# A change to a kernel

A Trainium2 kernel in raw Bass. Each change is traced through the code before it is run; then its result is given, and at the end why.

## The inputs

From the reference program:

~~~python
kernel_name = 'mk_recurrent_d1_jaxref_r8_c19768'
_drawn_inputs = setup_inputs
def setup_inputs(seed: int=0):
    np.random.seed(seed)
    _w = jnp.asarray
    def _L0_attn_setup():
        import jax, jax.numpy as jnp
        import numpy as np
        B, S, E, H = (2, 256, 256, 16)
        NOPE, ROPE, VD = (128, 64, 128)
        QH = NOPE + ROPE
        LORA = 64
        ROPE_THETA = 10000.0
        EPS = 1e-06
        def _rope(xp, cos, sin):
            d2 = xp.shape[-1] // 2
            x1, x2 = (xp[..., :d2], xp[..., d2:])
            return jnp.concatenate([x1 * cos - x2 * sin, x2 * cos + x1 * sin], axis=-1)
        key = jax.random.key(seed)
        ks = jax.random.split(key, 5)
        sd = lambda n: 1.0 / np.sqrt(n)
        return {'x': jax.random.normal(ks[0], (B, S, E), jnp.float32), 'wq': jax.random.normal(ks[1], (E, H * QH), jnp.float32) * sd(E), 'wkv_a': jax.random.normal(ks[2], (E, LORA + ROPE), jnp.float32) * sd(E), 'wkv_b': jax.random.normal(ks[3], (LORA, H * (NOPE + VD)), jnp.float32) * sd(LORA), 'wo': jax.random.normal(ks[4], (H * VD, E), jnp.float32) * sd(H * VD), 'kv_norm_scale': jnp.ones((LORA,), jnp.float32)}
    _L0_attn_in = _L0_attn_setup()
    def _L0_ffn_setup():
        import jax, jax.numpy as jnp
        import numpy as np
        HIDDEN = 256
        INTER = 704
        B, S = (2, 256)
        def _ternary(key, shape):
            return jax.random.randint(key, shape, -1, 2).astype(jnp.float32)
        key = jax.random.key(seed)
        ks = jax.random.split(key, 7)
        x = jax.random.normal(ks[0], (B, S, HIDDEN), dtype=jnp.float32)
        gate_w = _ternary(ks[1], (INTER, HIDDEN))
        up_w = _ternary(ks[2], (INTER, HIDDEN))
        down_w = _ternary(ks[3], (HIDDEN, INTER))
        gate_s = jax.random.uniform(ks[4], (INTER,), minval=0.01, maxval=0.1, dtype=jnp.float32)
        up_s = jax.random.uniform(ks[5], (INTER,), minval=0.01, maxval=0.1, dtype=jnp.float32)
        down_s = jax.random.uniform(ks[6], (HIDDEN,), minval=0.01, maxval=0.1, dtype=jnp.float32)
        return {'x': x, 'gate_w': gate_w, 'up_w': up_w, 'down_w': down_w, 'gate_s': gate_s, 'up_s': up_s, 'down_s': down_s}
    _L0_ffn_in = _L0_ffn_setup()
    _d = {'L0_attn_x': _L0_attn_in['x'], 'L0_attn_wq': _L0_attn_in['wq'], 'L0_attn_wkv_a': _L0_attn_in['wkv_a'], 'L0_attn_wkv_b': _L0_attn_in['wkv_b'], 'L0_attn_wo': _L0_attn_in['wo'], 'L0_attn_kv_norm_scale': _L0_attn_in['kv_norm_scale'], 'L0_ffn_gate_w': _L0_ffn_in['gate_w'], 'L0_ffn_up_w': _L0_ffn_in['up_w'], 'L0_ffn_down_w': _L0_ffn_in['down_w'], 'L0_ffn_gate_s': _L0_ffn_in['gate_s'], 'L0_ffn_up_s': _L0_ffn_in['up_s'], 'L0_ffn_down_s': _L0_ffn_in['down_s']}
    _x0 = _d['L0_attn_x']
    _d['L0_attn_x'] = jax.random.normal(jax.random.fold_in(jax.random.key(seed), 1), (1, 2048, 256), dtype=_x0.dtype)
    del _x0
    return _d
def setup_inputs(seed=0):
    import zlib
    import numpy as np
    out = dict(_drawn_inputs(seed))
    spreads = {'L0_attn_kv_norm_scale': (1.0, 0.6)}
    factors = {'L0_ffn_up_s': 2.809}
    for name, (base, spread) in spreads.items():
        noise = np.random.default_rng([zlib.crc32(name.encode()), seed]).standard_normal(out[name].shape)
        drawn = base * np.exp(spread * noise) if base else spread * noise
        out[name] = jnp.asarray(drawn.astype(out[name].dtype))
    for name, factor in factors.items():
        out[name] = (out[name] * factor).astype(out[name].dtype)
    return out
~~~

## The kernel

This version passes the check below. Parts that the changes do not touch are left out, as marked.

~~~python
from contextlib import ExitStack
import concourse.bass as bass
import concourse.mybir as mybir
F32 = mybir.dt.float32
F32R = mybir.dt.float32r
F16 = mybir.dt.float16
BF16 = mybir.dt.bfloat16
ALU = mybir.AluOpType
ACT = mybir.ActivationFunctionType
AX = mybir.AxisListType
P = 128
S, E = 2048, 256
H, NOPE, ROPE, VD, LORA = 16, 128, 64, 128, 64
INTER = 704
# ... lines 15 to 17 left out
NT = S // P
KE = E // P
BANK = 512
BLK = BANK // P
NG = NT // BLK
PAIRS = H // 2
QW = 2 * (NOPE + ROPE)
KVW = 2 * (NOPE + VD)
IT = -(-INTER // P)
SBANKS = 5
VW = 2 * LORA + 1
HALF = NT // 2
LAG = 2
PU = 2 * HALF
NU = PAIRS * PU
W0 = HALF * P
W12 = (HALF + 1) * P
TILE_ORDER = [t for k in range(HALF) for t in (NT - 1 - k, k)]
def step_of(u):
    return u % PU // 2
# ... lines 38 to 49 left out
def banks(u, m):
    n1 = -(-width(u, 1) // BANK)
    return (range(0, 2), range(2, 2 + n1), range(2 + n1, SBANKS))[m]
SPLIT, BY_ACT, BY_DVE = "split", "act", "dve"
class Slots:
    def __init__(self, base=None):
        self.kinds, self.counts, self.at = [], [], {}
        self.count = dict(base or {"ready": 0, "hi": 0, "act": 0, "dve": 0})
    def add(self, name, kind):
        self.count["ready"] += 1
        if kind == SPLIT:
            self.count["hi"] += 1
# ... lines 62 to 65 left out
    def after(self, kind, name):
        return self.counts[self.at[name]][kind]
class Steps:
    def __init__(self, names):
        self.names = names
        self.index = {n: i + 1 for i, n in enumerate(names)}
    def after(self, name):
        return self.index[name]
# ... lines 74 to 79 left out
KIND.update({f"q{h}{g}": SPLIT for h in "AB" for g in range(NG)})
KIND.update({f"outT{q}": SPLIT for q in range(NG)})
KIND.update({f"outP{q}{h}": BY_DVE for q in range(NG) for h in "ab"})
FFN_UP = [("up", w, k, half) for w in range(2) for k in range(KE) for half in range(2)]
FFN_DOWN = [("down", i) for i in range(IT // 2)]
FFN_PREP = FFN_UP + FFN_DOWN
KIND.update({"up": SPLIT, "down": SPLIT})
JOBS_BEFORE = {3: ["outP2a", "outP2b"], 4: ["outT3"], 5: ["outP3a"], 6: ["outP3b"]}
JOBS_OWN = {0: ["qB2"], 1: ["qA1"], 2: ["qB1"], 7: ["wvo"], 8: ["outT0"], 11: ["outP0a", "outP0b"], 12: ["outT1"],
            13: ["outP1a", "outP1b"], 14: ["outT2"]}
JOBS_NEXT = {4: ["wqT"], 5: ["wkvT"], 6: ["wabs"], 7: ["qA3"], 8: ["qB3"], 9: ["qA0"], 10: ["qB0"], 15: ["qA2"]}
JOBS_FIRST = {0: ["qA2"]}
FFN_COUNT = {7: 1, 8: 1, 9: 2, 10: 2, 12: 1, 14: 2, 15: 2}
EARLY = {PU * PAIRS - 1: (0, 2), PU * PAIRS: (2, 4)}
OUT_LAST = {j: (name, PAIRS - 1) for j, name in ((0, "outT2"), (1, "outP2a"), (2, "outP2b"), (5, "outT3"), (7, "outP3a"), (8, "outP3b"))}
def jobs_at(u):
    pair, k = divmod(u, PU)
    jobs = []
    if 0 <= u < NU:
        last = pair == PAIRS - 1
        jobs += [(name, pair - 1) for name in JOBS_BEFORE.get(k, ())] if pair > 0 else [(name, pair) for name in JOBS_FIRST.get(k, ())]
        jobs += [(name, pair) for name in JOBS_OWN.get(k, ()) if (name, pair) not in OUT_LAST.values()]
        if last:
            done = sum(n for i, n in FFN_COUNT.items() if i < k)
            jobs += FFN_PREP[done:done + FFN_COUNT.get(k, 0)]
        else:
            jobs += [(name, pair + 1) for name in JOBS_NEXT.get(k, ())]
# ... lines 107 to 112 left out
for u in range(-1, NU):
# ... lines 114 to 116 left out
for name in OUT_LAST.values():
# ... lines 118 to 120 left out
def after(kind, name):
    return slots_of(name).after(kind, name)
GROUP_ORDER = (3, 0, 2, 1)
def rope(g):
    return [f"rope{g}.{i}" for i in range(3)]
def side(h, g):
    return [f"{h}{g}hi", f"{h}{g}lo"]
POOL_KEY = [[f"rms{n}"] + [f"kr{n}.{i}" for i in range(6)] for n in range(NG)]
POOL_W = ["wpe_hi", "wpe_lo", "wkvs"]
# ... lines 130 to 140 stand in the diff
    steps = [(name, pair) for name in POOL_OWN.get(k, ())]
    if last:
        steps += POOL_FFN.get(k, [])
# ... lines 144 to 150 stand in the diff
    return NG * pair + GROUP_ORDER.index(g)
def scores_through(u, m=2):
    return 3 * u + m + 1
def queries_free(head, g, pair):
    if pair == 0:
        return 0
    return scores_through((pair - 1) * PU + (PU // 2 if g in (3, 0) else PU) - 2 + head)
def mla_gated_ffn_kernel(nc, x, wq, wkv_a, wkv_b, wo, kv_scale, gate_w, up_w, down_w, gate_s, up_s,
                         down_s, cos_in, sin_in, cosT_in, sinT_in, out):
    with ExitStack() as ctx:
        def sem(name):
            return ctx.enter_context(nc.semaphore(name))
        def sb(name, shape, dt=F32, where=ctx):
            return where.enter_context(nc.sbuf_tensor(name, shape, dt))
        xT_hi = sb("xT_hi", [P, KE, S], F32R)
        xT_lo = sb("xT_lo", [P, KE, S], F32R)
        acc = sb("acc", [P, NT, E])
        ident = sb("ident", [P, P])
        attn = ExitStack()
        def ab(name, shape, dt=F32):
# ... lines 171 to 180 stand in the diff
        wqT = ab("wqT", [P, 2, KE, P])
        wkvs = ab("wkvs", [P, KVW])
        wkT = ab("wkT", [P, 2, LORA])
        wvT = ab("wvT", [P, 2, 2, P])
        wo_sb = ab("wo_sb", [P, 2, E])
        Q_hi, Q_lo = [[None, None], [None, None]], [[None, None], [None, None]]
        for part, groups in enumerate(("30", "21")):
            for head in range(2):
                Q_hi[head][part] = ab(f"Q{'AB'[head]}{groups}_hi", [P, 2, BANK], F32R)
                Q_lo[head][part] = ab(f"Q{'AB'[head]}{groups}_lo", [P, 2, BANK], F32R)
        K_hi, K_lo = ab("K_hi", [P, S], F32R), ab("K_lo", [P, S], F32R)
        def queries(q, head, g):
            i = GROUP_ORDER.index(g)
            return q[head][i // 2][:, i % 2, :]
# ... lines 195 to 201 left out
        kcat = ub("kcat", [P, NT, 2 * LORA])
        kn = ub("kn", [P, NT, LORA])
        cos_sb = ub("cos_sb", [P, NT, ROPE // 2])
        sin_sb = ub("sin_sb", [P, NT, ROPE // 2])
        sq = ub("sq", [P, BLK, LORA])
        krope_c = ub("krope_c", [P, NT, ROPE])
        krope_s = ub("krope_s", [P, NT, ROPE])
        krot = ub("krot", [P, NT, ROPE])
# ... lines 210 to 218 left out
        prob0 = ab("prob0", [P, 2, W0])
        prob12 = ab("prob12", [P, 2, W12])
        hl0 = ab("hl0", [P, 2, 2 * W0], F16)
        hl12 = ab("hl12", [P, 2, 2 * W12], F16)
        pT0 = ab("pT0", [P, 2, 2 * HALF, P], F16)
        pT12 = ab("pT12", [P, 2, 2 * (HALF + 1), P], F16)
        o_tiles = ab("o_tiles", [P, 2, BLK, P])
        oT_hi = ab("oT_hi", [P, BANK], F32R)
        oT_lo = ab("oT_lo", [P, BANK], F32R)
        v = ab("v", [P, NT, VW + 1], F16)
        ones = ab("ones", [P, 1])
        wvo_hi = ab("wvo_hi", [P, E], F32R)
        wvo_lo = ab("wvo_lo", [P, E], F32R)
        scale_sb = ab("scale_sb", [LORA, 1])
        mask = ab("mask", [P, P], BF16)
        identb = ab("identb", [P, P], BF16)
        part_max = ab("part_max", [P, 2, 2])
        neg_max = ab("neg_max", [P, 4])
        rinv = ab("rinv", [P, 2, 4])
# ... lines 238 to 243 left out
        up_scale = fb("up_scale", [P, 2, IT])
# ... lines 245 to 260 left out
        x_loaded = [sem(f"x_loaded{n}") for n in range(NG)]
        consts_loaded = sem("consts_loaded")
        tables_loaded = [sem(f"tables_loaded{g}") for g in range(NG)]
        wq_loaded, wkv_loaded, wo_loaded = sem("wq_loaded"), sem("wkv_loaded"), sem("wo_loaded")
        slot_ready, hi_done = sem("slot_ready"), sem("hi_done")
        act_freed, dve_freed = sem("act_freed"), sem("dve_freed")
        pool_done = sem("pool_done")
# ... lines 268 to 271 left out
        swapped, rope_b = sem("swapped"), sem("rope_b")
# ... lines 273 to 275 left out
        turned0, turned12 = [[sem(f"turned{m}_even"), sem(f"turned{m}_odd")] for m in ("0", "12")]
# ... lines 277 to 311 left out
        def _(sp):
            xv = x[0].rearrange("(t p) d -> p t d", p=P)
            for n in range(NG):
                sp.dma_start(acc[:, BLK * n:BLK * n + BLK, :], xv[:, BLK * n:BLK * n + BLK, :]).then_inc(x_loaded[n], 16)
            def load(pair):
                wqv = wq.rearrange("(k e) n -> e k n", k=KE)
                sp.dma_start(wq_sb[:], wqv[:, :, pair * QW:(pair + 1) * QW]).then_inc(wq_loaded, 16)
                sp.dma_start(wkvs[0:LORA, :], wkv_b[:, pair * KVW:(pair + 1) * KVW]).then_inc(wkv_loaded, 16)
            def load_wo(pair):
                wov = wo.rearrange("(h d) n -> d h n", d=VD)
                sp.dma_start(wo_sb[:], wov[:, pair * 2:pair * 2 + 2, :]).then_inc(wo_loaded, 16)
            def load_ffn():
                whole = INTER // P
                rest = INTER - whole * P
                sp.wait_ge(pool_done, POOL.after("down_zero"))
                for w, src in enumerate((gate_w, up_w)):
                    sp.dma_start(up_raw[:, w, 0:whole, :], src[0:whole * P, :].rearrange("(t p) e -> p t e", p=P)).then_inc(ffn_loaded, 16)
                    sp.dma_start(up_raw[0:rest, w, whole, :], src[whole * P:INTER, :]).then_inc(ffn_loaded, 16)
                for w, src in enumerate((gate_s, up_s)):
                    with nc.allow_non_contiguous_dma(reason="scales, one value to a partition"):
                        sp.dma_start(up_scale[:, w, 0:whole], src[0:whole * P].rearrange("(t p) -> p t", p=P)).then_inc(ffn_loaded, 16)
                        sp.dma_start(up_scale[0:rest, w, whole:whole + 1], src[whole * P:INTER].rearrange("(p o) -> p o", o=1)).then_inc(ffn_loaded, 16)
                sp.dma_start(down_raw[:, :, 0:INTER], down_w.rearrange("(k p) i -> p k i", p=P)).then_inc(ffn_loaded, 16)
                with nc.allow_non_contiguous_dma(reason="scales, one value to a partition"):
                    sp.dma_start(down_scale[:], down_s.rearrange("(k p) -> p k", p=P)).then_inc(ffn_loaded, 16)
            def load_tables(g):
                sp.dma_start(cosT[:, query_cols(g)], cosT_in[:, query_cols(g)]).then_inc(tables_loaded[g], 16)
                sp.dma_start(sinT[:, query_cols(g)], sinT_in[:, query_cols(g)]).then_inc(tables_loaded[g], 16)
            def swap(g, pair):
                half = ROPE // 2
                sp.wait_ge(hi_done, after("hi", (f"qB{g}", pair)))
                n = group_no(g, pair)
                if n >= 1:
                    before = GROUP_ORDER[(n - 1) % NG], (n - 1) // NG
# ... lines 346 to 352 stand in the diff
                    sp.wait_ge(pv_done, scores_through(u - 2, 0))
                sp.dma_start_transpose(pT0[:, u % 2], hl0[:, u % 2, :]).then_inc(turned0[u % 2], 16)
            def turn_rest(u):
                sp.wait_ge(lo_dve, u + 1)
                sp.wait_ge(pool_done, POOL.after(("rest", u)))
                if u >= 2:
                    sp.wait_ge(pv_done, scores_through(u - 2, 2))
                sp.dma_start_transpose(pT12[:, u % 2], hl12[:, u % 2, :]).then_inc(turned12[u % 2], 16)
            load(0)
            load_wo(0)
            for g in GROUP_ORDER[:2]:
                load_tables(g)
            for g in GROUP_ORDER[:2]:
                swap(g, 0)
            for g in GROUP_ORDER[2:]:
# ... lines 368 to 377 stand in the diff
                    sp.wait_ge(pool_done, POOL.after(("wpe_lo", pair)))
                    load(pair + 1)
                if pair < PAIRS - 1 and k == 8:
                    sp.wait_ge(slot_ready, after("ready", ("wvo", pair)))
                    load_wo(pair + 1)
                if pair == PAIRS - 1 and k == 4:
                    load_ffn()
            sp.wait_ge(pv_done, 3 * NU)
            sp.dma_start(x_in[:], xv).then_inc(x_again, 16)
            yv = out[0].rearrange("(t p) d -> p t d", p=P)
            for u in range(2 * NG):
                sp.wait_ge(y_done, u + 1)
                sp.dma_start(yv[:, 2 * u:2 * u + 2, :], y[:, u % 2]).then_inc(stored[u % 2], 16)
            for done in stored:
                sp.wait_ge(done, 16 * NG)
        @block.tensor
        def _(pe_eng):
# ... lines 395 to 416 left out
            def prep_job(name, pair):
                ps = slot((name, pair))
                if name == "wqT":
                    pe_eng.wait_ge(wq_loaded, 16 * (pair + 1))
                    for h in range(2):
                        for k in range(KE):
                            c = h * (NOPE + ROPE)
                            last = nc.tensor.transpose(ps[:, (h * KE + k) * P:(h * KE + k + 1) * P], wq_sb[:, k, c:c + NOPE], ident[:])
                elif name == "wkvT":
                    pe_eng.wait_ge(pool_done, POOL.after(("wkvs", pair)))
                    for i in range(4):
                        last = nc.tensor.transpose(ps[:, i * P:(i + 1) * P], wkvs[:, i * P:(i + 1) * P], ident[:])
                elif name == "wabs":
                    pe_eng.wait_ge(act_freed, after("act", ("wkvT", pair)))
                    for k in range(KE):
                        for h in range(2):
                            c = k * P + h * LORA
                            last = nc.tensor.matmul(ps[:, c:c + LORA], wqT[:, h, k, :], wkT[:, h, :], start=True, stop=True)
                else:
                    h, g = "AB".index(name[1]), int(name[2])
                    pe_eng.wait_ge(dve_freed, after("dve", ("wabs", pair)))
                    pe_eng.wait_ge(pool_done, POOL.after(("wpe_lo", pair)))
                    if pair == 0:
                        pe_eng.wait_ge(dve_freed, after("dve", ("xT", g, KE - 1)))
                    c = query_cols(g)
                    last = exact(ps, [(wc_hi[:, k, h, :], wc_lo[:, k, h, :], xT_hi[:, k, c], xT_lo[:, k, c]) for k in range(KE)])
                last.then_inc(slot_ready, 1)
            def out_job(name, pair):
                ps = slot((name, pair))
                if name == "wvo":
                    pe_eng.wait_ge(wo_loaded, 16 * (pair + 1))
                    for h in range(2):
                        last = nc.tensor.matmul(ps[:, 0:E], wvT[:, pair % 2, h, :], wo_sb[:, h, :], start=(h == 0), stop=(h == 1))
# ... lines 450 to 452 left out
                if name.startswith("outT"):
                    pe_eng.wait_ge(norm_done, (pair * PU + 4 * q + 4) // 2)
# ... lines 455 to 463 left out
            def ffn_job(name):
                ps = slot(name)
                if name in FFN_UP:
                    _, w, k, half = name
                    pe_eng.wait_ge(pool_done, POOL.after(f"up_scaled{w}"))
                    for j in range(IT // 2):
                        last = nc.tensor.transpose(ps[:, j * P:(j + 1) * P], up_raw[:, w, half * (IT // 2) + j, k * P:(k + 1) * P], ident[:])
                else:
                    pe_eng.wait_ge(pool_done, POOL.after("down_scaled"))
# ... lines 473 to 484 left out
            def scores(u, m):
                pair, k = u // PU, step_of(u)
                head, t, w, k0 = head_of(u), tile_of(u, m), width(u, m), first_key(m)
                if u >= 1:
                    pe_eng.wait_ge(exp_done, scores_through(u - 1, max(i for i in range(3) if set(banks(u - 1, i)) & set(banks(u, m)))))
                if k % (HALF // 2) == 0 and m != 1:
                    g = t // BLK
                    pe_eng.wait_ge(dve_freed, after("dve", (f"q{'AB'[head]}{g}", pair)))
                    if pair == 0 and head == 0 and g in GROUP_ORDER[:2]:
                        pe_eng.wait_ge(queries_split, GROUP_ORDER.index(g) + 1)
                    else:
                        pe_eng.wait_ge(pool_done, POOL.after((f"{'AB'[head]}{g}lo", pair)))
                q = slice(t % BLK * P, (t % BLK + 1) * P)
                q_hi, q_lo = queries(Q_hi, head, t // BLK), queries(Q_lo, head, t // BLK)
                for i, b in enumerate(banks(u, m)):
                    c0 = i * BANK
                    c = min(BANK, w - c0)
                    ends = c0 + c == w and m > 0
                    for j, (a, kk) in enumerate(((q_hi, K_hi), (q_hi, K_lo), (q_lo, K_hi))):
                        mm = nc.tensor.matmul(s_ps[:, b, 0:c], a[:, q], kk[:, k0 + c0:k0 + c0 + c],
                                              start=(j == 0), stop=(j == 2 and not ends))
                    if ends:
                        mm = nc.tensor.matmul(s_ps[:, b, c - P:c], identb[:], mask[:], start=False, stop=True)
                mm.then_inc(scores_ready, 1)
            def weigh(u, m):
# ... lines 510 to 514 left out
                c0 = (LORA + 1) * (2 * head_of(u) + m // 2)
                whole, part = o_ps[:, c0:c0 + LORA + 1], o_ps[:, c0:c0 + LORA]
                for b in range(n):
                    kb = first_key(m) // P + b
                    nc.tensor.matmul(whole, pT[:, b, :], v[:, kb, 0:LORA + 1], start=(m != 1 and b == 0), stop=False)
                    nc.tensor.matmul(part, pT[:, b, :], v[:, kb, LORA + 1:VW], start=False, stop=False)
                    last = nc.tensor.matmul(whole, pT[:, n + b, :], v[:, kb, 0:LORA + 1], start=False, stop=(m > 0 and b == n - 1))
                last.then_inc(pv_done, 1)
            def setup_job(name):
                ps = slot(name)
                n = name[1]
                if name[0] == "xT":
                    k = name[2]
                    pe_eng.wait_ge(xn_done, BLK * (n + 1))
                    for j in range(BLK):
                        last = nc.tensor.transpose(ps[:, j * P:(j + 1) * P], acc[:, BLK * n + j, k * P:(k + 1) * P], ident[:])
                elif name[0] == "kv":
                    pe_eng.wait_ge(wkva_done, 2)
                    pe_eng.wait_ge(dve_freed, after("dve", ("xT", n, KE - 1)))
                    for j in range(BLK):
                        last = exact(ps[:, j * P:(j + 1) * P], [(*a, wkva_hi[:, k, :], wkva_lo[:, k, :]) for k, a in enumerate(x_tile(BLK * n + j))])
                else:
                    pe_eng.wait_ge(kcat_done, n + 1)
                    pe_eng.wait_ge(pool_done, POOL.after(f"kr{n}.5"))
                    for j in range(BLK):
                        last = nc.tensor.transpose(ps[:, j * P:(j + 1) * P], kcat[:, BLK * n + j, :], ident[:])
                last.then_inc(slot_ready, 1)
            def gate_up(j):
# ... lines 543 to 545 left out
                if j == 0:
                    pe_eng.wait_ge(exp_done, 3 * NU)
                    pe_eng.wait_ge(dve_freed, after("dve", FFN_DOWN[-1]))
                c = slice(n * BANK, (n + 1) * BANK)
# ... lines 550 to 554 left out
                if j in OUT_LAST:
                    out_job(*OUT_LAST[j])
            pe_eng.wait_ge(pool_done, POOL.after("ident"))
            for _ in range(WARM_UP):
                nc.tensor.transpose(o_ps[:, 0:P], ident[:], ident[:])
            for name in SETUP_ORDER:
                if name[0] in ("xT", "kv", "K"):
                    setup_job(name)
                else:
# ... lines 564 to 575 stand in the diff
                    weigh(u - LAG, 2)
                for name in jobs_at(u):
                    job(name)
                for j in range(*EARLY.get(u, (0, 0))):
                    gate_up(j)
            def down(n):
                pe_eng.wait_ge(hid_lo_done, IT * (n + 1))
                if n == 0:
                    pe_eng.wait_ge(norm_done, NU // 2)
# ... lines 585 to 594 left out
            for j in range(max(stop for _, stop in EARLY.values()), NG * IT):
# ... lines 596 to 598 left out
            down(NG - 1)
        @block.scalar
        def _(act):
            def copy(dst, src):
                return nc.scalar.activation(dst, src, ACT.Copy)
# ... lines 604 to 606 left out
            def prep_job(name, pair):
                ps = slot_of((name, pair))
                if name == "wqT":
                    copy(wqT[:].rearrange("p h k e -> p (h k e)"), ps).then_inc(act_freed, 1)
                elif name == "wkvT":
                    blocks = ps.rearrange("p (h v c) -> p h v c", h=2, v=2)
                    copy(wkT[:], blocks[:, :, 0, 0:LORA])
                    copy(wvT[:, pair % 2, 0, 0:LORA], blocks[:, 0, 1, 0:LORA])
                    copy(wvT[:, pair % 2, 1, LORA:P], blocks[:, 1, 1, 0:LORA]).then_inc(act_freed, 1)
                elif name == "wabs":
                    copy(wc_hi[:, :, :, ROPE:P], ps[:, 0:KE * P].rearrange("p (k h c) -> p k h c", k=KE, h=2)).then_inc(hi_done, 1)
# ... lines 618 to 628 stand in the diff
            def out_job(name, pair):
                if name == "wvo":
                    copy(wvo_hi[:], slot_of((name, pair))[:, 0:E]).then_inc(hi_done, 1)
                elif name.startswith("outT"):
                    copy(oT_hi[:], slot_of((name, pair))).then_inc(hi_done, 1)
            def ffn_job(name):
                ps = slot_of(name)
                if name == FFN_UP[0]:
                    act.wait_ge(pool_done, POOL.after(("B1lo", PAIRS - 1)))
                    act.wait_ge(scores_ready, scores_through((PAIRS - 1) * PU + PU // 2 - 1))
                if name in FFN_UP:
                    _, w, k, half = name
                    c = IT // 2 * P
                    copy(upT_hi[:, w, k, half * c:(half + 1) * c], ps[:, 0:c]).then_inc(hi_done, 1)
                else:
                    i = name[1]
                    copy(downT_hi[:, 2 * i:2 * i + 2, :].rearrange("p t e -> p (t e)"), ps).then_inc(hi_done, 1)
            def job(name):
                if name in FFN_PREP:
                    ffn_job(name)
                elif name[0].startswith("out") or name[0] == "wvo":
                    out_job(*name)
                else:
                    prep_job(*name)
# ... lines 653 to 662 stand in the diff
                    act.wait_ge(pool_done, POOL.after(("low", u - 2)))
                elif m > 0 and u >= 2:
                    act.wait_ge(lo_dve, u - 1)
                    act.wait_ge(pool_done, POOL.after(("rest", u - 2)))
                r = (2 * u + m // 2) % 4
                nc.scalar.activation(prob_of(u, m), score_bank(u, m), ACT.Exp, bias=neg_max[:, r:r + 1]).then_inc(exp_done, 1)
            def prob_high(u, m):
                act.wait_ge(exp_done, scores_through(u, m))
                if u >= 2:
                    act.wait_ge(turned_sem(u - 2, m), turned_count(u - 2))
                copy(halves_of(u, m)[:, 0:width(u, m)], prob_of(u, m)).then_inc(prob_hi, 1)
# ... lines 674 to 677 left out
            for name in SETUP_ORDER:
                if name[0] == "xT":
                    _, n, k = name
                    copy(xT_hi[:, k, n * BANK:(n + 1) * BANK], slot_of(name)).then_inc(hi_done, 1)
                elif name[0] == "kv":
                    n = name[1]
                    copy(kraw[:, BLK * n:BLK * n + BLK, :].rearrange("p t c -> p (t c)"), slot_of(name)).then_inc(act_freed, 1)
                elif name[0] == "K":
                    _, n = name
                    copy(K_hi[:, n * BANK:(n + 1) * BANK], slot_of(name)).then_inc(hi_done, 1)
# ... lines 688 to 692 left out
            for u in range(NU + 1):
                if u < NU:
# ... lines 695 to 700 left out
                if u < NU:
                    pair, k = divmod(u, PU)
                    if k in ROPE_B_OWN:
                        rope_of_b(ROPE_B_OWN[k], pair)
                    if k in ROPE_B_NEXT and pair < PAIRS - 1:
                        rope_of_b(ROPE_B_NEXT[k], pair + 1)
                    prob_high(u, 1)
                    prob_high(u, 2)
            def hidden_hi(j):
# ... lines 710 to 713 left out
                copy(hid_hi[:, n % 2, it, :], hid[:, j % 2, :]).then_inc(hid_hi_done, 1)
# ... lines 715 to 720 left out
            for j in range(NG * IT):
# ... lines 722 to 725 left out
                if j in OUT_LAST:
                    out_job(*OUT_LAST[j])
# ... lines 728 to 736 left out
        def _(dve):
# ... lines 738 to 742 left out
            def lo_of(name, dst, hi, cols=slice(0, BANK)):
                dve.wait_ge(hi_done, after("hi", name))
                nc.vector.tensor_tensor(dst, slot_bank(name)[:, cols], hi, ALU.subtract).then_inc(dve_freed, 1)
            def wabs_lo_of(name):
                dve.wait_ge(hi_done, after("hi", name))
                nc.vector.tensor_tensor(wc_lo[:, :, :, ROPE:P], slot_bank(name)[:, 0:KE * P].rearrange("p (k h c) -> p k h c", k=KE, h=2),
                                        f32(wc_hi[:, :, :, ROPE:P]), ALU.subtract).then_inc(dve_freed, 1)
            def query_lo(name):
                h, g = "AB".index(name[0][1]), int(name[0][2])
                dve.wait_ge(hi_done, after("hi", name))
                nc.vector.tensor_tensor(queries(Q_lo, h, g)[ROPE:P, :], slot_bank(name)[ROPE:P, :], f32(queries(Q_hi, h, g)[ROPE:P, :]),
                                        ALU.subtract).then_inc(dve_freed, 1)
            def out_job(name, pair):
# ... lines 756 to 763 left out
                high, low = TILE_ORDER[4 * q + 2 * half:4 * q + 2 * half + 2]
                tiles = acc[:, low:high + 1:high - low, :]
                dve.wait_ge(slot_ready, after("ready", (name, pair)))
                ps = slot_bank((name, pair)).rearrange("p (t e) -> p t e", t=2)
                nc.vector.tensor_tensor(tiles, ps, tiles, ALU.add).then_inc(dve_freed, 1)
# ... lines 769 to 785 left out
            def row_max(u, m):
                src = score_bank(u, m)
                r = (2 * u + m // 2) % 4
                dve.wait_ge(scores_ready, scores_through(u, m))
                if m == 2:
                    nc.vector.tensor_reduce(neg_max[:, r:r + 1], src, AX.X, ALU.max, negate=True).then_inc(max_ready, 1)
                    return
                nc.vector.tensor_reduce(part_max[:, u % 2, m:m + 1], src, AX.X, ALU.max).then_inc(part_done, 1)
# ... lines 794 to 801 left out
            def normalise(u):
# ... lines 803 to 807 left out
                nc.vector.reciprocal(r, o[:, :, :, LORA]).then_inc(recip_done, 1)
                dve.wait_ge(recip_done, n + 1)
                q, j = divmod(k // 2, 2)
                if j == 0 and (q >= 2 or pair > 0):
                    dve.wait_ge(slot_ready, after("ready", (f"outT{(q - 2) % NG}", pair - (q < 2))))
                nc.vector.tensor_tensor(o_tiles[:, q % 2, 2 * j:2 * j + 2, :].rearrange("p t (h c) -> p h t c", h=2), o[:, :, :, 0:LORA],
                                        r.unsqueeze(3).to_broadcast([P, 2, 2, LORA]), ALU.mult).then_inc(norm_done, 1)
# ... lines 815 to 823 left out
            def normalise_x(n):
                dve.wait_ge(pool_done, POOL.after(f"rstd{n}"))
                for t in range(BLK * n, BLK * n + BLK):
                    nc.vector.tensor_scalar(acc[:, t, :], acc[:, t, :], mv[:, t, 0:1], rstd[:, t:t + 1],
                                            ALU.subtract, ALU.mult).then_inc(xn_done, 1)
# ... lines 829 to 832 left out
            def squares(n):
# ... lines 834 to 836 left out
                then_wait(nc.vector.tensor_tensor(sq[:], ckv, ckv, ALU.mult))
                then_wait(nc.vector.tensor_reduce(ss[:, tiles], sq[:], AX.X, ALU.add))
                nc.vector.tensor_scalar(ms_eps[:, tiles], ss[:, tiles], 1.0 / LORA, EPS_RMS, ALU.mult, ALU.add).then_inc(ms_ready, 1)
            def values_and_keys(n):
                tiles = slice(BLK * n, BLK * n + BLK)
                dve.wait_ge(pool_done, POOL.after(f"rms{n}"))
                then_wait(nc.vector.tensor_tensor(kn[:, tiles, :], kraw[:, tiles, 0:LORA],
                                                  rms[:, tiles].unsqueeze(2).to_broadcast([P, BLK, LORA]), ALU.mult))
                then_wait(nc.vector.tensor_copy(v[:, tiles, 0:LORA], kn[:, tiles, :]))
                nc.vector.tensor_tensor(v[:, tiles, LORA + 1:VW], kn[:, tiles, :], v[:, tiles, 0:LORA], ALU.subtract)
                nc.vector.tensor_scalar(kcat[:, tiles, ROPE:P], kn[:, tiles, :], SCALE, None, ALU.mult).then_inc(kcat_done, 1)
# ... lines 848 to 850 left out
            def split_first(g):
                src = pe[0:ROPE, group_no(g, 0) % 2, :]
                hi, lo = queries(Q_hi, 0, g)[0:ROPE, :], queries(Q_lo, 0, g)[0:ROPE, :]
                dve.wait_ge(pool_done, POOL.after((f"rope{g}.2", 0)))
                then_wait(nc.vector.tensor_copy(hi, src))
                nc.vector.tensor_tensor(lo, src, f32(hi), ALU.subtract).then_inc(queries_split, 1)
# ... lines 857 to 893 left out
            def hidden(j):
# ... lines 895 to 897 left out
                nc.vector.tensor_tensor(hid[:, j % 2, :], s_ps[:, 2 * (j % 2) + 1, :], silu_g[:, j % 2, :], ALU.mult).then_inc(hid_done, 1)
                if j in OUT_LAST:
                    out_job(*OUT_LAST[j])
            for u in range(-1, NU + LAG + 1):
                if u == NU + LAG:
# ... lines 903 to 906 left out
                if u + 1 < NU:
                    row_max(u + 1, 0)
                    row_max(u + 1, 1)
                if u <= NU:
                    for name in jobs_at(u - 1):
                        job(name)
                if 0 <= u < NU:
                    prob_low(u, 3 - smaller(u))
                if u + 1 < NU:
                    row_max(u + 1, 2)
            def finish(u):
# ... lines 918 to 921 left out
                nc.vector.tensor_tensor(y[:, u % 2], gate[:, u % 2], acc[:, tiles, :], ALU.mult).then_inc(gated, 1)
# ... lines 923 to 926 left out
            for j in range(NG * IT):
# ... lines 928 to 932 left out
            for u in range(2 * NG - 4, 2 * NG):
                finish(u)
        @block.gpsimd
        def _(pool):
            def run(name, issue, *waits):
                value = POOL.after(name)
                if value > 1:
                    pool.wait_ge(pool_done, value - 1)
                for s, n in waits:
                    pool.wait_ge(s, n)
                issue().then_inc(pool_done, 1)
            def tt(dst, a, b, op):
                return lambda: nc.gpsimd.tensor_tensor(dst, a, b, op)
            def memset(ap, value):
                return lambda: nc.gpsimd.memset(ap, value)
            def weight_step(name, pair):
                pew = wq_sb[:].rearrange("p k (h c) -> p k h c", h=2)[:, :, :, NOPE:NOPE + ROPE]
                if name == "wpe_hi":
                    free = ((slot_ready, after("ready", ("qB1", pair - 1))),) if pair > 0 else ()
                    run((name, pair), tt(wc_hi[:, :, :, 0:ROPE], pew, ones[:].unsqueeze(2).unsqueeze(3).to_broadcast([P, KE, 2, ROPE]), ALU.mult),
                        (wq_loaded, 16 * (pair + 1)), *free)
                elif name == "wpe_lo":
                    run((name, pair), tt(wc_lo[:, :, :, 0:ROPE], pew, wc_hi[:, :, :, 0:ROPE].bitcast(F32), ALU.subtract))
                else:
                    run((name, pair), tt(wkvs[0:LORA, :], wkvs[0:LORA, :], scale_sb[:].to_broadcast([LORA, KVW]), ALU.mult),
                        (wkv_loaded, 16 * (pair + 1)), (consts_loaded, 64))
            def rope_step(name, pair):
                g, i = int(name[4]), int(name[6])
                n = group_no(g, pair)
# ... lines 962 to 968 stand in the diff
                else:
                    run((name, pair), tt(turned, turned, q_swap[:], ALU.add))
# ... lines 971 to 977 stand in the diff
                    added = ((rope_b, n + 1),) if head else ()
                    run((name, pair), tt(hi, src, ones[0:ROPE, :].to_broadcast([ROPE, BANK]), ALU.mult), *free, *added)
                else:
                    run((name, pair), tt(lo, src, hi.bitcast(F32), ALU.subtract))
            def ffn_step(name):
                if name == "up_zero":
                    run(name, memset(up_raw[:, :, IT - 1, :], 0.0))
                elif name == "up_scale_zero":
                    run(name, memset(up_scale[:], 0.0))
                elif name == "down_zero":
                    run(name, memset(down_raw[:, :, INTER:IT * P], 0.0))
                elif name == "down_scaled":
                    run(name, tt(down_raw[:], down_raw[:], down_scale[:].unsqueeze(2).to_broadcast([P, KE, IT * P]), ALU.mult), (ffn_loaded, 16 * 10))
                else:
                    w = int(name[-1])
                    run(name, tt(up_raw[:, w], up_raw[:, w], up_scale[:, w, :].unsqueeze(2).to_broadcast([P, IT, E]), ALU.mult), (ffn_loaded, 16 * 10))
            def step(name):
                if isinstance(name, str):
                    ffn_step(name)
                elif name[0].startswith("rope"):
                    rope_step(*name)
                elif name[0] in POOL_W:
                    weight_step(*name)
                else:
                    split_step(*name)
            def prob_low(u, m):
                w = width(u, m)
                both = halves_of(u, m)
                run(("rest" if m else "low", u), tt(both[:, w:2 * w], prob_of(u, m), both[:, 0:w], ALU.subtract), (prob_hi, scores_through(u, m)))
            def rotate(name, src, dst, c_buf, s_buf, n, *waits):
                half = ROPE // 2
# ... lines 1009 to 1014 left out
                run(name(0), tt(whole(c_buf), whole(src), table(cos_sb, 2), ALU.mult), *waits)
                run(name(1), tt(part(s_buf, 0), part(src, 1), table(sin_sb, 1), ALU.mult))
                run(name(2), tt(part(s_buf, 1), part(src, 0), table(sin_sb, 1), ALU.mult))
                run(name(3), tt(part(dst, 0), part(c_buf, 0), part(s_buf, 0), ALU.subtract))
                run(name(4), tt(part(dst, 1), part(c_buf, 1), part(s_buf, 1), ALU.add))
            def key_scale(n):
                c = slice(BLK * n, BLK * n + BLK)
                run(f"rms{n}", tt(rms[:, c], ms_eps[:, c], minus_half[:], ALU.pow), (ms_ready, n + 1))
            def rotate_key(n):
                c = slice(BLK * n, BLK * n + BLK)
                rotate(lambda i: f"kr{n}.{i}", kraw[:, c, LORA:P], krot[:, c, :], krope_c[:, c, :], krope_s[:, c, :], n,
                       (act_freed, after("act", ("kv", n))), (consts_loaded, 64))
                run(f"kr{n}.5", lambda: nc.gpsimd.tensor_scalar(kcat[:, c, 0:ROPE], krot[:, c, :], SCALE, 1.0, ALU.mult, ALU.mult))
            run("half", memset(minus_half[:], -0.5))
            run("ones", memset(ones[:], 1.0))
            run("ident0", memset(ident[:], 0.0))
            run("ident", lambda: nc.gpsimd.affine_select(out=ident[:], in_=ident[:], compare_op=ALU.not_equal, fill=1.0,
                                                         base=0, pattern=[[-1, P]], channel_multiplier=1))
            run("wkvs0", memset(wkvs[LORA:P, :], 0.0))
            run("wvT0", memset(wvT[:], 0.0))
            run("v1", memset(v[:, :, LORA:LORA + 1], 1.0))
            run("identb", lambda: nc.gpsimd.tensor_copy(identb[:], ident[:]))
            run("mask0", memset(mask[:], 0.0))
            run("mask", lambda: nc.gpsimd.affine_select(out=mask[:], in_=mask[:], compare_op=ALU.is_ge, fill=MASKED,
                                                        base=0, pattern=[[-1, P]], channel_multiplier=1))
            for n in range(NG):
                c = slice(BLK * n, BLK * n + BLK)
                run(f"rstd{n}", tt(rstd[:, c], var_eps[:, c], minus_half[:], ALU.pow), (var_ready, n + 1))
# ... lines 1043 to 1048 left out
            for name in rope(3):
                rope_step(name, 0)
            key_scale(2)
            rotate_key(2)
            key_scale(3)
            rotate_key(3)
            for name in side("B", 3):
                split_step(name, 0)
            for name in rope(0):
                rope_step(name, 0)
            for name in side("B", 0):
# ... lines 1060 to 1067 stand in the diff
                if j == 0:
                    pool.wait_ge(pool_done, POOL.after(("rest", NU - 1)))
                pool.wait_ge(hid_hi_done, j + 1)
                nc.gpsimd.tensor_tensor(hid_lo[:, n % 2, it, :], hid[:, j % 2, :], hid_hi[:, n % 2, it, :].bitcast(F32), ALU.subtract).then_inc(hid_lo_done, 1)
_INS = ["L0_attn_x", "L0_attn_wq", "L0_attn_wkv_a", "L0_attn_wkv_b", "L0_attn_wo", "L0_attn_kv_norm_scale",
        "L0_ffn_gate_w", "L0_ffn_up_w", "L0_ffn_down_w", "L0_ffn_gate_s", "L0_ffn_up_s", "L0_ffn_down_s"]
def kernel(**inputs):
    import numpy as _np
    import concourse.bacc as _bacc
# ... lines 1077 to 1079 left out
    inv = (1.0 / _np.float32(10000.0) ** (_np.arange(0, ROPE, 2, dtype=_np.float32) / _np.float32(ROPE))).astype(_np.float32)
# ... lines 1081 to 1083 left out
    sign = _np.repeat(_np.float32([-1, 1, -1, 1]), ROPE // 2)[:, None]
# ... lines 1085 to 1091 left out
    for name in ("cos_dram", "sin_dram"):
        args.append(nc.dram_tensor(name, (S, ROPE // 2), F32, kind="ExternalInput").ap())
    for name in ("cosT_dram", "sinT_dram"):
        args.append(nc.dram_tensor(name, (P, S), F32, kind="ExternalInput").ap())
# ... lines 1096 to 1099 left out
~~~

## The check

Each version is built for the chip and then run in the instruction-level simulator with its race detector on. The run must end, and the outputs must be finite and agree with the reference within bounds. A version can fail by a data race, a semaphore race, a deadlock, NaN or inf, wrong values, a read of memory that it has not written, or a refusal by the build. The simulator fills memory that was never written with NaN and refuses most reads of bytes that still belong to an earlier tile.

## Change 1, to the kernel above

~~~diff
--- before.py
+++ after.py
@@ -130,11 +130,12 @@
 POOL_SETUP = ["half", "ones", "ident0", "ident", "wkvs0", "wvT0", "v1", "identb", "mask0", "mask"] + [
     f"rstd{n}" for n in range(NG)] + [(w, 0) for w in POOL_W] + POOL_KEY[0] + POOL_KEY[1] + [(r, 0) for r in rope(3)] + POOL_KEY[2] + POOL_KEY[3] + [
     (r, 0) for r in side("B", 3) + rope(0) + side("B", 0)]
-POOL_NEXT = {1: ["wkvs"], 6: ["wpe_hi", "wpe_lo"], 9: rope(3)[:1], 10: rope(3)[1:], 11: rope(0)[:1] + side("A", 3), 12: rope(0)[1:] + ["B3hi"],
-             13: ["B3lo"] + side("A", 0), 14: side("B", 0)}
-POOL_OWN = {1: rope(2)[:1], 2: rope(2)[1:], 3: rope(1)[:1] + side("A", 2), 4: rope(1)[1:] + ["B2hi"], 5: ["B2lo"] + side("A", 1), 6: side("B", 1)}
+POOL_NEXT = {1: ["wkvs"], 3: ["wpe_hi"], 4: ["wpe_lo"], 9: ["rope3.0"], 10: ["rope3.1", "rope3.2"], 11: side("A", 3), 12: ["rope0.0", "B3hi"],
+             13: ["rope0.1", "rope0.2"], 14: side("A", 0) + ["B3lo"], 15: side("B", 0)}
+POOL_OWN = {1: ["rope2.0"], 2: ["rope2.1", "rope2.2"], 3: side("A", 2), 4: ["rope1.0", "B2hi"], 5: ["rope1.1", "rope1.2"], 6: side("A", 1) + ["B2lo"],
+            7: side("B", 1)}
 POOL_FFN = {4: ["up_zero", "up_scale_zero", "down_zero"], 6: ["up_scaled0"], 7: ["up_scaled1"], 8: ["down_scaled"]}
-ROPE_B_OWN, ROPE_B_NEXT = {4: 2, 6: 1}, {12: 3, 14: 0}
+ROPE_B_OWN, ROPE_B_NEXT = {4: 2, 7: 1}, {12: 3, 15: 0}
 def steps_at(u):
     pair, k = divmod(u, PU)
     last = pair == PAIRS - 1
@@ -144,7 +145,7 @@
     else:
         steps += [(name, pair + 1) for name in POOL_NEXT.get(k, ())]
     return steps
-POOL = Steps(POOL_SETUP + [name for u in range(NU) for name in [("low", u), ("rest", u)] + steps_at(u)])
+POOL = Steps(POOL_SETUP + [name for u in range(NU) for name in [("low", u)] + steps_at(u)[:1] + [("rest", u)] + steps_at(u)[1:]])
 def query_cols(g):
     return slice(g * BANK, (g + 1) * BANK)
 def group_no(g, pair):
@@ -171,10 +172,10 @@
             return sb(name, shape, dt, attn)
         cosT = ab("cosT", [P, S])
         sinT = ab("sinT", [P, S])
-        q_pe = ab("q_pe", [P, BANK])
+        q_pe = ab("q_pe", [P, 2, BANK])
         q_swap = ab("q_swap", [P, BANK])
         pe = ab("pe", [P, 2, BANK])
-        pe_b = ab("pe_b", [LORA, 2, BANK])
+        pe_b = ab("pe_b", [LORA, BANK])
         wq_sb = ab("wq_sb", [P, KE, QW])
         wc_hi = ab("wc_hi", [P, KE, 2, P], F32R)
         wc_lo = ab("wc_lo", [P, KE, 2, P], F32R)
@@ -346,7 +347,7 @@
                     sp.wait_ge(pool_done, POOL.after((f"rope{before[0]}.2", before[1])))
                 for i in range(4):
                     a, b = slice(i * half, (i + 1) * half), slice((i ^ 1) * half, (i ^ 1) * half + half)
-                    sp.dma_start(q_swap[a, :], q_pe[b, :]).then_inc(swapped, 16)
+                    sp.dma_start(q_swap[a, :], q_pe[b, n % 2, :]).then_inc(swapped, 16)
             def turn_first(u):
                 sp.wait_ge(pool_done, POOL.after(("low", u)))
                 if u >= 2:
@@ -368,10 +369,10 @@
                 load_tables(g)
             for u in range(NU):
                 pair, k = divmod(u, PU)
+                turn_first(u)
                 for name in jobs_at(u - 1):
                     if name[0].startswith("qB"):
                         swap(int(name[0][2:]), name[1])
-                turn_first(u)
                 turn_rest(u)
                 if pair < PAIRS - 1 and k == 0:
                     sp.wait_ge(slot_ready, after("ready", ("wabs", pair)))
@@ -564,12 +565,16 @@
                     prep_job(*name)
             pe_eng.wait_ge(dve_freed, SETUP.count["dve"])
             for u in range(-1, NU + LAG):
+                first = (u + 1) % PU == 0
                 if u + 1 < NU:
                     scores(u + 1, 0)
-                    scores(u + 1, 1)
+                    if not first:
+                        scores(u + 1, 1)
                 if u >= LAG:
                     weigh(u - LAG, 0)
                 if u + 1 < NU:
+                    if first:
+                        scores(u + 1, 1)
                     scores(u + 1, 2)
                 if u >= LAG:
                     weigh(u - LAG, 1)
@@ -618,11 +623,11 @@
                 else:
                     h, g = "AB".index(name[1]), int(name[2])
                     n = group_no(g, pair)
-                    if n >= 1:
-                        before = GROUP_ORDER[(n - 1) % NG], (n - 1) // NG
-                        act.wait_ge(swapped, 64 * n)
+                    if n >= 2:
+                        before = GROUP_ORDER[(n - 2) % NG], (n - 2) // NG
+                        act.wait_ge(swapped, 64 * (n - 1))
                         act.wait_ge(pool_done, POOL.after((f"rope{before[0]}.0", before[1])))
-                    copy(q_pe[h * ROPE:(h + 1) * ROPE, :], ps[0:ROPE, :])
+                    copy(q_pe[h * ROPE:(h + 1) * ROPE, n % 2, :], ps[0:ROPE, :])
                     if pair > 0:
                         act.wait_ge(scores_ready, queries_free(h, g, pair))
                     copy(queries(Q_hi, h, g)[ROPE:P, :], ps[ROPE:P, :]).then_inc(hi_done, 1)
@@ -653,10 +658,10 @@
             def rope_of_b(g, pair):
                 n = group_no(g, pair)
                 act.wait_ge(pool_done, POOL.after((f"rope{g}.2", pair)))
-                if n >= 2:
-                    before = GROUP_ORDER[(n - 2) % NG], (n - 2) // NG
+                if n >= 1:
+                    before = GROUP_ORDER[(n - 1) % NG], (n - 1) // NG
                     act.wait_ge(pool_done, POOL.after((f"B{before[0]}lo", before[1])))
-                copy(pe_b[:, n % 2, :], pe[ROPE:P, n % 2, :]).then_inc(rope_b, 1)
+                copy(pe_b[:], pe[ROPE:P, n % 2, :]).then_inc(rope_b, 1)
             def exponentials(u, m):
                 act.wait_ge(max_ready, 2 * u + 1 + m // 2)
                 if m == 0 and u >= 2:
@@ -962,7 +967,7 @@
                 turned = pe[:, n % 2, :]
                 if i == 0:
                     done = ((queries_split, n - 1),) if 2 <= n < 4 else ()
-                    run((name, pair), tt(turned, q_pe[:], cosT[:, query_cols(g)], ALU.mult), (hi_done, after("hi", (f"qB{g}", pair))),
+                    run((name, pair), tt(turned, q_pe[:, n % 2, :], cosT[:, query_cols(g)], ALU.mult), (hi_done, after("hi", (f"qB{g}", pair))),
                         (tables_loaded[g], 32), *done)
                 elif i == 1:
                     run((name, pair), tt(q_swap[:], q_swap[:], sinT[:, query_cols(g)], ALU.mult), (swapped, 64 * (n + 1)))
@@ -971,7 +976,7 @@
             def split_step(name, pair):
                 head, g = "AB".index(name[0]), int(name[1])
                 n = group_no(g, pair)
-                src = (pe_b if head else pe)[0:ROPE, n % 2, :]
+                src = pe_b[:] if head else pe[0:ROPE, n % 2, :]
                 hi, lo = queries(Q_hi, head, g)[0:ROPE, :], queries(Q_lo, head, g)[0:ROPE, :]
                 if name.endswith("hi"):
                     free = ((scores_ready, queries_free(head, g, pair)),) if pair > 0 else ()
@@ -1060,8 +1065,10 @@
                 split_step(name, 0)
             for u in range(NU):
                 prob_low(u, 0)
+                for name in steps_at(u)[:1]:
+                    step(name)
                 prob_low(u, smaller(u))
-                for name in steps_at(u):
+                for name in steps_at(u)[1:]:
                     step(name)
             for j in range(NG * IT):
                 n, it = divmod(j, IT)
~~~

### Trace

1. The hunks, in order.
 - `POOL_NEXT`, `POOL_OWN`, `ROPE_B_OWN`, `ROPE_B_NEXT`: the slots of Pool's rope, split and `wpe` steps, and of ACT's `pe_b` copies. `POOL_FFN` is context only.
 - `POOL`: the first step of each unit now comes before `("rest", u)`.
 - Buffers: `q_pe` goes from 2 to 4 KiB per partition, `pe_b` from 4 to 2 KiB.
 - SP: `swap` reads `q_pe[b, n % 2, :]`, and `turn_first` comes before the swaps.
 - PE: for `(u + 1) % PU == 0`, `weigh(u - LAG, 0)` comes before `scores(u + 1, 1)`.
 - ACT: the q copy waits on group n-2, and `rope_of_b` waits on group n-1.
 - Pool: `rope_step` and `split_step` index the new shapes, and the main loop matches the new list.

2. Numbers: NT=16, HALF=8, PU=16, PAIRS=8, NU=128. Group numbers are g3=4p, g0=4p+1, g2=4p+2, g1=4p+3. The Pool loop issues low, `steps_at(u)[:1]`, rest, `steps_at(u)[1:]`, which is the order of the `POOL` list. Each `run` waits for `value - 1`, so Pool is totally ordered and the counts agree. For an empty list both slices are empty.

3. Can ACT overwrite `q_pe` early? Group n writes slot n%2, whose last user was n-2. `act.wait_ge(swapped, 64 * (n - 1))` covers swaps 0 to n-2, and the `rope….0` wait covers the Pool read. For n=2 that is 64 and `rope3.0`.
 Could increments of swap n-1 satisfy the wait? Swap n-1 is issued only after `rope….2` of n-2, and `rope….1` before that waited for `64 * (n + 1)` of its own n. All of swap n-2 has therefore landed. Closed for both the data and the semaphore.

4. Is `q_swap` still safe as a single buffer? `swap` waits for `rope{before}.2` of n-1, its last reader. Swap of g1 at SP k=3 needs `rope2.2` (k=2). Swap of g3 at k=9 needs `rope1.2` (k=5). Swap of g0 at k=11 needs `rope3.2` (k=10). Swap of g2 at k=1 needs `rope0.2` (k=13 of the previous pair). No cycle.

5. Is `pe_b` safe as a single buffer? ACT's copy for group n waits for `B…lo` of n-1. At k=4 that is B0lo (previous k=15), at k=7 B2lo (k=6), at k=12 B1lo (k=7), at k=15 B3lo (k=14). The copies are issued before `prob_high(u, 1)`, so B1hi and B0hi, which now precede rest, do not wait on rest of the same unit. In setup, rope0 follows B3lo on Pool, so the new wait is already implied.

6. `pe` slots: `rope2.0` (k=1) follows B3lo, `rope1.0` (k=4) follows B0lo, `rope3.0` (k=9) follows B2lo (k=6), and `rope0.0` (k=12) follows B1lo (k=7). Each `B…hi` had waited for `rope_b`, which covers ACT's read of `pe`.

7. Early `wpe_hi` at k=3: its `slot_ready` wait names `qB1` of the current pair (job at k=2), the last q job of that pair. `wq_sb` is loaded at SP k=0 and `wq_loaded` is waited. The `wabs` job at k=6 writes other columns later. Closed.

8. PE order: at u=15, `weigh(13, 0)` moves ahead of `scores(16, 1)`. It needs the transpose of unit 13, which comes from scores made at PE trip 12. The opening waits of `weigh` are left out, but its printed inputs do not need scores of unit 16. Query waits: `scores(8, …)` needs A1lo at k=6, and `scores(16, …)` needs A0lo at k=14, both on Pool before those units. No cycle in the printed lines.

9. Shapes: `pe_b[:]` is [64, 512], and `q_pe[:, n % 2, :]` is [128, 512] in SBUF, legal for Pool. Net space is +2 KiB -2 KiB = 0.

10. The last pair, p=7, takes `POOL_FFN` instead of `POOL_NEXT`. Formerly k=4 ran `rope1.1`, `rope1.2`, `B2hi`, then `up_zero`, `up_scale_zero`, `down_zero`. Now k=4 runs `rope1.0`, rest, `B2hi`, `up_zero`, `up_scale_zero`, `down_zero`, and `rope1.1`, `rope1.2` wait until k=5. Do the FFN buffers share bytes with what these two steps read, among it `q_swap` and `sinT`?

11. The FFN allocation lines (238 to 260) are partly left out, so the addresses must be inferred. In KiB per partition: xT 32, acc 16, ident 0.5, cosT and sinT 16, q_pe to pe_b 12, weights wq_sb to wo_sb about 14.5, Q 32, K 16, prob, hl and pT 51, o_tiles 4, oT 4, v about 4, wvo 2. That is about 204, against the roughly 208 usable that the Trainium skill gives on its SBUF page. `up_raw` [P,2,6,256] needs 12 and `down_raw` 6, so they can only reuse attention memory.

12. Which attention memory? `attn = ExitStack()` opens with `cosT` and `sinT` first. `fb` buffers allocated after that stack closes begin there, and the gap before `up_scale` fits `up_raw` as the first. ACT's first upT write waits for `B1lo` and for scores through the first half of the last pair, which suits buffers running on over `pe`, `pe_b` and the first Q tiles. The old placement of `up_zero` directly after rope1's last step agrees as well.

13. On that layout `cosT` is bytes 0-8 KiB, `sinT` 8-16 KiB and `up_raw` 0-12 KiB. `rope1.1` reads `sinT[:, 512:1024]`, bytes 10-12 KiB. `up_zero` writes `up_raw[:, 1, 5, :]`, bytes 11-12 KiB, before `rope1.1` on Pool, so half of that table slice is already zero.

14. Worse, SP at k=4 runs `load_ffn()` after `POOL.after("down_zero")`. Its DMA into `up_raw[:, 1, 0:5]` (6-11 KiB) and tile 5 covers the same bytes. That wait used to lie after `rope1.2`; now `rope1.1` comes later in Pool's order and waits only for `swapped` and its Pool predecessor. Nothing orders the DMA write with Pool's read of `sinT`. `rope1.0` reads `cosT` before `up_zero`, so that read is covered.

15. Remaining: `down_scaled` at k=8 now precedes rest 8 and waits for `ffn_loaded` 160. SP issued those loads at k=4, so there is no hang. B1lo at the end of k=7 precedes ACT's first FFN job at k=8.

16. The double buffer, the single `pe_b` and the PE reorder hold. The fault expected is in the last pair: FFN loads overwrite `sinT` while `rope1.1` is still to come, with no edge between DMA and Pool. Wrong values on a chip would follow from the zeros too, but the race detector should report the unordered accesses first. The remaining doubt is the unseen allocation, inferred from space and waits.

Verdict before the run: it fails with a data race (chance of passing: 14 in 100).

### Result

The version failed with a data race.

~~~text
RaceCondition: Single-core race (core 0)
WRITE(up_scale) without proper synchronization with prior op READ(q_pe) that updates swapped to 2000, but this WRITE only waited on swapped >= 1984. The prior op is SDMA packets on HWDGE queue of SP (qSPDynamicHW) engines 0,1,2,3,4,5,6,7,8,9,10,11,12,13,14,15 (#391 on engine 0).
Prior Instruction I-1100 :  SP DMACopy wait:S[pool_done]>=505 out=[dt.float32@q_swap_set:[[512, 32], [1, 512]]] in=[dt.float32@q_pe_set+33280:[[1024, 32], [1, 512]]] queue=qSPDynamicHW mode=Copy oob_is_err=True cce_op=AluOpType.bypass single_packet=False ant_dge_precooked=False  update:S[swapped]+=16
Current Instruction I-20313 :  PL Memset wait:S[pool_done]>=514 out=[dt.float32@up_scale_set:[[12, 128], [1, 12]]] mode=Const constant=0  update:S[pool_done]++1
~~~

## Trying a fix

The write is `up_scale_zero` of the last pair (`pool_done` >= 514, so step 515). The earlier read is the first DMA of g1's swap, group 31, from `q_pe` slot 1: it raises `swapped` from 1984 to 2000. Pool's last `swapped` wait was `rope2.1` of group 30, 64 * 31 = 1984. `rope1.1`, which waits for 2048, the change moved to k=5, while `POOL_FFN` kept the zeros at k=4. Steps 10 to 14 found this misplaced order, but named `sinT`; the reported bytes are `q_pe`. Behind `rope1.2` the zeros and loads follow all reads of the tables, `q_pe` and `q_swap`. Moving the zeros to k=5 does that for all of them; a lone `swapped` wait would leave `sinT` exposed. `load_ffn` moves along, behind `turn_rest(5)`.

~~~diff
--- before.py
+++ after.py
@@ -135,5 +135,5 @@
 POOL_OWN = {1: ["rope2.0"], 2: ["rope2.1", "rope2.2"], 3: side("A", 2), 4: ["rope1.0", "B2hi"], 5: ["rope1.1", "rope1.2"], 6: side("A", 1) + ["B2lo"],
             7: side("B", 1)}
-POOL_FFN = {4: ["up_zero", "up_scale_zero", "down_zero"], 6: ["up_scaled0"], 7: ["up_scaled1"], 8: ["down_scaled"]}
+POOL_FFN = {5: ["up_zero", "up_scale_zero", "down_zero"], 6: ["up_scaled0"], 7: ["up_scaled1"], 8: ["down_scaled"]}
 ROPE_B_OWN, ROPE_B_NEXT = {4: 2, 7: 1}, {12: 3, 15: 0}
 def steps_at(u):
@@ -382,5 +382,5 @@
                     sp.wait_ge(slot_ready, after("ready", ("wvo", pair)))
                     load_wo(pair + 1)
-                if pair == PAIRS - 1 and k == 4:
+                if pair == PAIRS - 1 and k == 5:
                     load_ffn()
             sp.wait_ge(pv_done, 3 * NU)
~~~

Pool now runs `rope1.1`, rest 5, `rope1.2`, then the zeros, so the wait for 2048 and both rope reads precede every FFN write there. The loads still wait for `down_zero`, and `up_scaled0` at k=6 still follows them. Counts come from the same list and no buffer changes size. No wait cycle appears, since rest 5 needs nothing after `load_ffn`. Left-out allocations could hide another overlap, though the FFN inputs likely end before `pe`. Chance of passing: 86 in 100.

The patched version passed the check.

The run confirms that zeroing at k=5, after `rope1.1` and `rope1.2`, cures the fault in the simulator; the patched version was not run on a chip. The double buffer and the single `pe_b` stay, while zeros and loads start one unit later. `load_ffn` was already held by `down_zero`, and no run tested its move alone. "would leave `sinT` exposed" rests on left-out allocation lines, so it is only likely.

## Why change 1 failed

`rope1.1` carries Pool's only wait for the end of group 31's swap. Before the change it stood at k=4 ahead of `up_zero`, so every FFN write on Pool came after that wait, and `load_ffn` inherited it through `down_zero`.

The rule is the race detector's; the missing wait comes from the code. A chip could be harmed (not run): the Trainium skill's DMA page gives completion only by the full semaphore count, so zeros could reach `q_swap`.

The trace in hindsight. Steps 10 to 14 decided it: FFN zeroing at k=4 now precedes `rope1.1`. The pair they named differs, though: step 14 blames the load into `up_raw` against Pool's read of `sinT`. The message reports a memset against SP's read of `q_pe`, which step 10 left out of its question ("`q_swap` and `sinT`").

Step 11, "weights wq_sb to wo_sb about 14.5": 3+2+2+2+2+0.5+2+2 = 15.5 KiB. Step 15, "B1lo at the end of k=7": `up_scaled1` follows it there. Step 12, "directly after rope1's last step": `B2hi` stood between `rope1.2` and `up_zero`, as step 10 lists.

Steps 11 to 13 inferred the layout from left-out lines. The result settles only that `up_scale` shares bytes with `q_pe`; the `sinT` overlap stays likely. The patched version lacks that second fault too, since `rope1.1` precedes `up_zero`.

To carry over. When a step that carries a semaphore wait is moved later in an engine's order, check every following write into reused memory that relied on that wait, including against DMA reads of the old buffer.
